# Placement of the MLP weight and bias loads within the sync engine's lookup steps

A Trainium2 kernel in raw Bass, reviewed for correctness before it was run.

## The reference

~~~python
import numpy as np
import jax
import jax.numpy as jnp
def _softmax(x, axis=-1):
    return jax.nn.softmax(x, axis=axis)
def _gelu(x):
    return jax.nn.gelu(x, approximate=True)
def _silu(x):
    return jax.nn.silu(x)
def _sigmoid(x):
    return jax.nn.sigmoid(x)
def _layernorm(x, axis=-1, eps=1e-05):
    m = jnp.mean(x, axis=axis, keepdims=True)
    v = jnp.var(x, axis=axis, keepdims=True)
    return (x - m) / jnp.sqrt(v + eps)
def _scatter_add(tgt, idx, src, axis=0):
    return tgt.at[idx].add(src)
def _segment_sum(src, seg, n):
    return jax.ops.segment_sum(src, seg, n)
kernel_name = 'mk_dlrm_tower_d1_rec_r8_5defe3'
def setup_inputs(seed: int=0):
    np.random.seed(seed)
    _w = jnp.asarray
    def _rec_inputs():
        import jax
        import jax.numpy as jnp
        _tk = jax.random.key(seed)
        ids = jnp.stack([jax.random.randint(jax.random.fold_in(_tk, 200 + f), (512,), 0, v, jnp.int32) for f, v in enumerate([125000, 12500, 1000, 12500, 12500, 1000, 12500, 12500, 1250, 1000, 12500, 1000, 1250, 1000, 1250, 12500, 1250, 12500, 1000, 1250, 1000, 1250, 1000, 1000, 1250, 1250])], axis=1)
        tbl_0 = 0.05 * jax.random.normal(jax.random.fold_in(_tk, 500 + 0), (125000, 128), jnp.float32)
        tbl_1 = 0.05 * jax.random.normal(jax.random.fold_in(_tk, 500 + 1), (12500, 128), jnp.float32)
        tbl_2 = 0.05 * jax.random.normal(jax.random.fold_in(_tk, 500 + 2), (1000, 128), jnp.float32)
        tbl_3 = 0.05 * jax.random.normal(jax.random.fold_in(_tk, 500 + 3), (12500, 128), jnp.float32)
        tbl_4 = 0.05 * jax.random.normal(jax.random.fold_in(_tk, 500 + 4), (12500, 128), jnp.float32)
        tbl_5 = 0.05 * jax.random.normal(jax.random.fold_in(_tk, 500 + 5), (1000, 128), jnp.float32)
        tbl_6 = 0.05 * jax.random.normal(jax.random.fold_in(_tk, 500 + 6), (12500, 128), jnp.float32)
        tbl_7 = 0.05 * jax.random.normal(jax.random.fold_in(_tk, 500 + 7), (12500, 128), jnp.float32)
        tbl_8 = 0.05 * jax.random.normal(jax.random.fold_in(_tk, 500 + 8), (1250, 128), jnp.float32)
        tbl_9 = 0.05 * jax.random.normal(jax.random.fold_in(_tk, 500 + 9), (1000, 128), jnp.float32)
        tbl_10 = 0.05 * jax.random.normal(jax.random.fold_in(_tk, 500 + 10), (12500, 128), jnp.float32)
        tbl_11 = 0.05 * jax.random.normal(jax.random.fold_in(_tk, 500 + 11), (1000, 128), jnp.float32)
        tbl_12 = 0.05 * jax.random.normal(jax.random.fold_in(_tk, 500 + 12), (1250, 128), jnp.float32)
        tbl_13 = 0.05 * jax.random.normal(jax.random.fold_in(_tk, 500 + 13), (1000, 128), jnp.float32)
        tbl_14 = 0.05 * jax.random.normal(jax.random.fold_in(_tk, 500 + 14), (1250, 128), jnp.float32)
        tbl_15 = 0.05 * jax.random.normal(jax.random.fold_in(_tk, 500 + 15), (12500, 128), jnp.float32)
        tbl_16 = 0.05 * jax.random.normal(jax.random.fold_in(_tk, 500 + 16), (1250, 128), jnp.float32)
        tbl_17 = 0.05 * jax.random.normal(jax.random.fold_in(_tk, 500 + 17), (12500, 128), jnp.float32)
        tbl_18 = 0.05 * jax.random.normal(jax.random.fold_in(_tk, 500 + 18), (1000, 128), jnp.float32)
        tbl_19 = 0.05 * jax.random.normal(jax.random.fold_in(_tk, 500 + 19), (1250, 128), jnp.float32)
        tbl_20 = 0.05 * jax.random.normal(jax.random.fold_in(_tk, 500 + 20), (1000, 128), jnp.float32)
        tbl_21 = 0.05 * jax.random.normal(jax.random.fold_in(_tk, 500 + 21), (1250, 128), jnp.float32)
        tbl_22 = 0.05 * jax.random.normal(jax.random.fold_in(_tk, 500 + 22), (1000, 128), jnp.float32)
        tbl_23 = 0.05 * jax.random.normal(jax.random.fold_in(_tk, 500 + 23), (1000, 128), jnp.float32)
        tbl_24 = 0.05 * jax.random.normal(jax.random.fold_in(_tk, 500 + 24), (1250, 128), jnp.float32)
        tbl_25 = 0.05 * jax.random.normal(jax.random.fold_in(_tk, 500 + 25), (1250, 128), jnp.float32)
        _rk = jax.random.fold_in(_tk, 7)
        r_bottom_output = -0.000520686 + 1.00062 * jax.random.normal(jax.random.fold_in(_rk, 101), (512, 128), jnp.float32)
        W_top1 = 0.0456912 * jax.random.normal(jax.random.fold_in(_tk, 801), (479, 512), jnp.float32)
        W_top2 = 0.0441942 * jax.random.normal(jax.random.fold_in(_tk, 802), (512, 256), jnp.float32)
        W_top3 = 0.0625 * jax.random.normal(jax.random.fold_in(_tk, 803), (256, 1), jnp.float32)
        b_top1 = jnp.zeros((512,), jnp.float32)
        b_top2 = jnp.zeros((256,), jnp.float32)
        return (r_bottom_output, ids, tbl_0, tbl_1, tbl_2, tbl_3, tbl_4, tbl_5, tbl_6, tbl_7, tbl_8, tbl_9, tbl_10, tbl_11, tbl_12, tbl_13, tbl_14, tbl_15, tbl_16, tbl_17, tbl_18, tbl_19, tbl_20, tbl_21, tbl_22, tbl_23, tbl_24, tbl_25, W_top1, b_top1, W_top2, b_top2, W_top3)
    r_bottom_output, ids, tbl_0, tbl_1, tbl_2, tbl_3, tbl_4, tbl_5, tbl_6, tbl_7, tbl_8, tbl_9, tbl_10, tbl_11, tbl_12, tbl_13, tbl_14, tbl_15, tbl_16, tbl_17, tbl_18, tbl_19, tbl_20, tbl_21, tbl_22, tbl_23, tbl_24, tbl_25, W_top1, b_top1, W_top2, b_top2, W_top3 = _rec_inputs()
    def _L0_rec_setup():
        import jax, jax.numpy as jnp
        import numpy as np
        NUM_FEATURES = 27
        _TRIU_I, _TRIU_J = np.triu_indices(NUM_FEATURES, k=1)
        key = jax.random.key(seed)
        k1, k2 = jax.random.split(key)
        bottom_output = jax.random.normal(k1, (2048, 128), dtype=jnp.float32)
        embeddings = jax.random.normal(k2, (2048, 26, 128), dtype=jnp.float32)
        return {'bottom_output': bottom_output, 'embeddings': embeddings}
    _L0_rec_all = _L0_rec_setup()
    _L0_rec_in = {k: v for k, v in _L0_rec_all.items() if k in ()}
    del _L0_rec_all
    return {'r_bottom_output': r_bottom_output, 'ids': ids, 'tbl_0': tbl_0, 'tbl_1': tbl_1, 'tbl_2': tbl_2, 'tbl_3': tbl_3, 'tbl_4': tbl_4, 'tbl_5': tbl_5, 'tbl_6': tbl_6, 'tbl_7': tbl_7, 'tbl_8': tbl_8, 'tbl_9': tbl_9, 'tbl_10': tbl_10, 'tbl_11': tbl_11, 'tbl_12': tbl_12, 'tbl_13': tbl_13, 'tbl_14': tbl_14, 'tbl_15': tbl_15, 'tbl_16': tbl_16, 'tbl_17': tbl_17, 'tbl_18': tbl_18, 'tbl_19': tbl_19, 'tbl_20': tbl_20, 'tbl_21': tbl_21, 'tbl_22': tbl_22, 'tbl_23': tbl_23, 'tbl_24': tbl_24, 'tbl_25': tbl_25, 'W_top1': W_top1, 'b_top1': b_top1, 'W_top2': W_top2, 'b_top2': b_top2, 'W_top3': W_top3}
def reference(r_bottom_output, ids, tbl_0, tbl_1, tbl_2, tbl_3, tbl_4, tbl_5, tbl_6, tbl_7, tbl_8, tbl_9, tbl_10, tbl_11, tbl_12, tbl_13, tbl_14, tbl_15, tbl_16, tbl_17, tbl_18, tbl_19, tbl_20, tbl_21, tbl_22, tbl_23, tbl_24, tbl_25, W_top1, b_top1, W_top2, b_top2, W_top3):
    import jax
    import jax.numpy as jnp
    def _L0_rec_ref(bottom_output, embeddings):
        import jax, jax.numpy as jnp
        import numpy as np
        NUM_FEATURES = 27
        _TRIU_I, _TRIU_J = np.triu_indices(NUM_FEATURES, k=1)
        all_emb = jnp.concatenate([bottom_output[:, None, :], embeddings], axis=1)
        gram = jnp.einsum('bfd,bgd->bfg', all_emb, all_emb)
        return gram[:, _TRIU_I, _TRIU_J]
    e = jnp.stack([tbl_0[ids[:, 0]], tbl_1[ids[:, 1]], tbl_2[ids[:, 2]], tbl_3[ids[:, 3]], tbl_4[ids[:, 4]], tbl_5[ids[:, 5]], tbl_6[ids[:, 6]], tbl_7[ids[:, 7]], tbl_8[ids[:, 8]], tbl_9[ids[:, 9]], tbl_10[ids[:, 10]], tbl_11[ids[:, 11]], tbl_12[ids[:, 12]], tbl_13[ids[:, 13]], tbl_14[ids[:, 14]], tbl_15[ids[:, 15]], tbl_16[ids[:, 16]], tbl_17[ids[:, 17]], tbl_18[ids[:, 18]], tbl_19[ids[:, 19]], tbl_20[ids[:, 20]], tbl_21[ids[:, 21]], tbl_22[ids[:, 22]], tbl_23[ids[:, 23]], tbl_24[ids[:, 24]], tbl_25[ids[:, 25]]], axis=1)
    z = _L0_rec_ref(r_bottom_output, e)
    z = z.reshape(z.shape[0], -1)
    h = jnp.concatenate([z, r_bottom_output], axis=1)
    h = jnp.maximum(h @ W_top1 + b_top1, 0.0)
    h = jnp.maximum(h @ W_top2 + b_top2, 0.0)
    y = h @ W_top3
    return y
_drawn_inputs = setup_inputs
def setup_inputs(seed=0):
    import zlib
    import numpy as np
    out = dict(_drawn_inputs(seed))
    spreads = {'b_top1': (0.0, 0.1), 'b_top2': (0.0, 0.1)}
    factors = {}
    for name, (base, spread) in spreads.items():
        noise = np.random.default_rng([zlib.crc32(name.encode()), seed]).standard_normal(out[name].shape)
        drawn = base * np.exp(spread * noise) if base else spread * noise
        out[name] = jnp.asarray(drawn.astype(out[name].dtype))
    for name, factor in factors.items():
        out[name] = (out[name] * factor).astype(out[name].dtype)
    return out
~~~

## The kernel before

This version passed the check below.

~~~python
from contextlib import ExitStack
import concourse.bass as bass
from concourse import mybir
FP32 = mybir.dt.float32
FP32R = mybir.dt.float32r
INT32 = mybir.dt.int32
ALU = mybir.AluOpType
ACT = mybir.ActivationFunctionType
def feature_slots(small, first_half, F):
    always = [f for f in range(1, F) if f not in small]
    return [0] + always + small[first_half:] + small[:first_half]
def triangle(F, CH):
    rows = [F - 1 - CH * m for m in range(F // CH)]
    return rows, [sum(rows[:m]) for m in range(len(rows))]
def dlrm_program(nc, bottom_t, ids, ids_t, tables, small, first_half, w1_pairs, w1_bottom, b1, W2, b2, W3, y_out):
    P = 128
    D, B = bottom_t.shape
    TABLES = len(tables)
    F = TABLES + 1
    TILES = B // P
    FS = 32
    GS = P // FS
    GROUPS = P // GS
    H1, H2 = W2.shape
    N1, N2 = H1 // P, H2 // P
    NR = 8
    Q = tables[small[0] - 1].shape[0] // NR
    assert all(tables[f - 1].shape[0] == NR * Q for f in small)
    HB = B // 2
    TH = TILES // 2
    lookups = [(0, j) for j in range(first_half)] + [(1, j) for j in range(len(small))]
    LK = len(lookups)
    half_done = [first_half - 1, LK - 1]
    def splits(q):
        return lookups[q][1] not in [j for _, j in lookups[:q]]
    def by_act(q):
        return 1 + q % 2 if splits(q) else 2
    def chunks_a(q):
        return sum(by_act(i) for i in range(q))
    def chunks_v(q):
        return NR * q - chunks_a(q)
    RA, RV = 4, 8
    RI = 4
    slots = feature_slots(small, first_half, F)
    slot_of = {f: s for s, f in enumerate(slots)}
    TU = 4
    def gathered(t):
        return slots[1:F - (first_half if t < TH else len(small))]
    def xunits(t):
        g = gathered(t)
        return [g[i:i + TU] for i in range(0, len(g), TU)]
    place = {f: k for k, f in enumerate(gathered(0))}
    GB = 4
    GU = 2 * GB
    NG = GROUPS // GU
    last = TILES - 1
    FR = 3
    CH = 3
    rows, first_row = triangle(F, CH)
    KZ = sum(rows)
    PACKS = len(rows)
    WEIGHTS = 6
    def xposes(t, u0=0, u1=F):
        return [("xpose", t, u) for u in range(u0, min(u1, len(xunits(t))))]
    def grams(t):
        return [("gram", NG * t + v) for v in range(NG)]
    def smalls(q0, q1):
        return [("small", q) for q in range(q0, q1)]
    def woven(steps, others, start=0):
        out = []
        others = list(others)
        for n, x in enumerate(steps[:-1]):
            out.append(x)
            if n >= start and others:
                out.append(others.pop(0))
        return out + others + steps[-1:]
    def named(text):
        kinds = {"s": "small", "g": "gram", "a": "layer 1", "b": "layer 2", "c": "layer 3"}
        return [("xpose", int(w[1]), int(w[2])) if w[0] == "x" else (kinds[w[0]], int(w[1:])) for w in text.split()]
    plan = woven(smalls(0, first_half), xposes(0), 2)
    plan += woven(grams(0), xposes(1, 0, 2))
    plan += named("s7 x12 s8 x13 s9 x14 a0 g4 s10 g5 s11 x20 g6 s12 b0 g7 s13 x21 s14 x22 c0 s15 x23 x24")
    plan += named("g8 x30 g9 x31 g10 g11 a1 x32 b1 x33 c1 x34 g12 g13 g14 g15 a2 b2 c2 a3 b3 c3")
    xsteps = [x for x in plan if x[0] in ("small", "xpose")]
    def copier(x):
        return "dve" if x[0] == "xpose" and x[1] and x[2] % 2 else "act"
    def copies_by(engine, x):
        return sum(copier(y) == engine for y in xsteps[:xsteps.index(x) + 1])
    def fills(x):
        return sum(y[0] != "small" for y in xsteps[:xsteps.index(x) + 1])
    ctx = ExitStack()
    with ctx:
        def sb(name, shape, dt=FP32):
            return ctx.enter_context(nc.sbuf_tensor(name, shape, dt))
        def pb(name, shape):
            return ctx.enter_context(nc.psum_tensor(name, shape, FP32))
        def sem(name):
            return ctx.enter_context(nc.semaphore(name))
        idx = sb("idx", [P, TILES, TABLES], INT32)
        ident = sb("ident", [P, P])
        row_int = sb("row_int", [P, NR], INT32)
        row = sb("row", [P, NR])
        minus_row = sb("minus_row", [P, NR])
        feat = sb("feat", [P, 2, len(gathered(0)), D])
        whole = sb("whole", [Q, 3, NR, D])
        hi = sb("hi", [Q, len(small), NR, D], FP32R)
        lo = sb("lo", [Q, len(small), NR, D], FP32R)
        ids_all = sb("ids_all", [Q, RI, HB], INT32)
        distance = sb("distance", [Q, HB])
        onehot_a = sb("onehot_a", [Q, RA, HB], FP32R)
        onehot_v = sb("onehot_v", [Q, RV, HB], FP32R)
        featT = sb("featT", [D, FR * P, FS])
        bottomT = sb("bottomT", [D, B])
        z = sb("z", [F, F, P])
        zT = sb("zT", [P, 2, CH, P])
        w1z = sb("w1z", [KZ, CH, H1])
        w1b = sb("w1b", [D, H1])
        w2 = sb("w2", [P, N1, H2])
        w3 = sb("w3", [P, N2])
        b1c = sb("b1c", [P, N1])
        b2c = sb("b2c", [P, N2])
        h1 = sb("h1", [P, N1, P])
        h2 = sb("h2", [P, N2, P])
        y = sb("y", [1, B])
        psX = [pb(f"psX{i}", [P, TU, P]) for i in range(2)]
        psG = [pb(f"psG{i}", [P, 2, 512]) for i in range(2)]
        psL = [pb(f"psL{i}", [P, 4, P]) for i in range(2)]
        idx_in = sem("idx_in")
        bottom_in = sem("bottom_in")
        rows_in = [[sem(f"rows_in_{t}_{u}") for u in range(len(xunits(t)))] for t in range(TILES)]
        whole_in = [sem(f"whole_in_{i}") for i in range(3)]
        ids_in = [sem(f"ids_in_{i}") for i in range(RI)]
        weights_in = sem("weights_in")
        ident_zeroed = sem("ident_zeroed")
        ident_made = sem("ident_made")
        row_numbered = sem("row_numbered")
        row_made = sem("row_made")
        pads_zeroed = sem("pads_zeroed")
        hi_made = sem("hi_made")
        lo_made = sem("lo_made")
        distance_made = sem("distance_made")
        onehot_a_made = sem("onehot_a_made")
        onehot_v_made = sem("onehot_v_made")
        onehot_a_used = sem("onehot_a_used")
        onehot_v_used = sem("onehot_v_used")
        xfilled = sem("xfilled")
        xcopied_a = sem("xcopied_a")
        xcopied_v = sem("xcopied_v")
        gram_done = sem("gram_done")
        zcopied_a = sem("zcopied_a")
        zcopied_v = sem("zcopied_v")
        packed = [sem(f"packed_{i}") for i in range(2)]
        packed_by_pool = sem("packed_by_pool")
        l1_done = sem("l1_done")
        h1_a = sem("h1_a")
        h1_v = sem("h1_v")
        l2_done = sem("l2_done")
        h2_a = sem("h2_a")
        h2_v = sem("h2_v")
        l3_done = sem("l3_done")
        y_made = sem("y_made")
        y_out_done = sem("y_out_done")
        xcopied = {"act": xcopied_a, "dve": xcopied_v}
        block = ctx.enter_context(nc.Block())
        def gram_block(n, s):
            v = psG[n % 2][FS * s:FS * s + F, :, 0:GB * GS * F]
            return v.rearrange("i k (g s j) -> i s j k g", g=GB, s=GS)[:, s]
        def z_block(n, s):
            b0 = GS * GU * (n % NG)
            v = z[:, :, b0:b0 + GS * GU].rearrange("i j (k g s) -> i s j k g", k=2, s=GS)
            return v[:, s]
        def tileT(t):
            b0 = P * ((t + 1) % FR)
            return featT[:, b0:b0 + P, :]
        def pack(eng, t, m, done):
            eng.dma_start(zT[first_row[m]:first_row[m] + rows[m], t % 2, :, :],
                          z[CH * m + 1:F, CH * m:CH * m + CH, :]).then_inc(done, 16)
        POOL_PACKS = 3
        @block.sync
        def _(sp):
            def load_ids(q):
                h, j = lookups[q]
                if q >= RI:
                    sp.wait_ge(onehot_a_made, chunks_a(q - RI + 1))
                    sp.wait_ge(onehot_v_made, chunks_v(q - RI + 1))
                sp.dma_start(ids_all[:, q % RI], ids_t[small[j] - 1:small[j], HB * h:HB * (h + 1)].to_broadcast([Q, HB])
                             ).then_inc(ids_in[q % RI], 16)
            def load_small(j):
                if j >= 3:
                    sp.wait_ge(lo_made, j - 2)
                sp.dma_start(whole[:, j % 3], tables[small[j] - 1].rearrange("(q r) d -> q r d", r=NR)
                             ).then_inc(whole_in[j % 3], 16)
            sp.dma_start(idx[:], ids.rearrange("(t p) f -> p t f", p=P)).then_inc(idx_in, 16)
            for j in range(2):
                load_small(j)
                load_ids(j)
            load_small(2)
            for q in range(2, RI):
                load_ids(q)
            sp.dma_start(bottomT[:], bottom_t).then_inc(bottom_in, 16)
            WEIGHT_LOADS = [
                (w1z[:], w1_pairs.rearrange("(c p) n -> p c n", c=CH)),
                (w1b[:], w1_bottom),
                (w2[:], W2.rearrange("(k p) n -> p k n", p=P)),
                (w3[:], W3.rearrange("(k p) o -> p (k o)", p=P)),
                (b1c[:], b1.rearrange("(k p) -> p k", p=P)),
                (b2c[:], b2.rearrange("(k p) -> p k", p=P)),
            ]
            def pack_tile(t):
                sp.wait_ge(zcopied_a, 2 * NG * (t + 1))
                sp.wait_ge(zcopied_v, 2 * NG * (t + 1))
                if t >= 2:
                    sp.wait_ge(l1_done, N1 * (t - 1))
                for m in range(POOL_PACKS if t == last else 0, PACKS):
                    pack(sp, t, m, packed[t % 2])
            for kind, *at in plan:
                if kind == "small":
                    q = at[0]
                    if q + 3 < LK and splits(q + 3):
                        load_small(lookups[q + 3][1])
                    if q + RI < LK:
                        load_ids(q + RI)
                    if 0 <= q - 4 < WEIGHTS:
                        with nc.allow_non_contiguous_dma(reason="a bias or a weight column over partitions"):
                            sp.dma_start(*WEIGHT_LOADS[q - 4]).then_inc(weights_in, 16)
                elif kind == "gram" and at[0] % NG == NG - 1:
                    pack_tile(at[0] // NG)
            sp.wait_ge(y_made, TILES)
            sp.dma_start(y_out.rearrange("b o -> o b"), y[0:1, :]).then_inc(y_out_done, 16)
            sp.wait_ge(y_out_done, 16)
        @block.gpsimd
        def _(pool):
            nc.gpsimd.memset(ident[:], 0.0).then_inc(ident_zeroed, 1)
            nc.gpsimd.iota(row_int[:], pattern=[[1, NR]], base=0, channel_multiplier=NR).then_inc(row_numbered, 1)
            pool.wait_ge(ident_zeroed, 1)
            nc.gpsimd.affine_select(out=ident[:], in_=ident[:], compare_op=ALU.not_equal, fill=1.0, base=0,
                                    pattern=[[-1, P]], channel_multiplier=1).then_inc(ident_made, 1)
            pool.wait_ge(idx_in, 16)
            for t in range(TILES):
                for u, unit in enumerate(xunits(t)):
                    if t >= 2:
                        pool.wait_ge(xfilled, fills(("xpose", t - 2, u)))
                    for f in unit:
                        nc.gpsimd.indirect_dma_start(
                            feat[:, t % 2, place[f], :], None, tables[f - 1],
                            bass.IndirectOffsetOnAxis(idx[:, t, f - 1:f], 0)).then_inc(rows_in[t][u], 16)
            pool.wait_ge(zcopied_a, 2 * NG * TILES)
            pool.wait_ge(zcopied_v, 2 * NG * TILES)
            pool.wait_ge(l1_done, N1 * (last - 1))
            for m in range(POOL_PACKS):
                pack(pool, last, m, packed_by_pool)
        @block.tensor
        def _(pe):
            def x_free(n):
                if n >= 2:
                    before = xsteps[n - 2]
                    pe.wait_ge(xcopied[copier(before)], copies_by(copier(before), before))
            def look_up(n, q):
                x_free(n)
                h, j = lookups[q]
                pe.wait_ge(hi_made, j + 1)
                pe.wait_ge(lo_made, j + 1)
                out = psX[n % 2][:, 0:TH, :].rearrange("d t b -> d (t b)")
                ca = by_act(q)
                for r in range(ca):
                    k = chunks_a(q) + r
                    pe.wait_ge(onehot_a_made, k + 1)
                    nc.tensor.matmul(out, hi[:, j, r, :], onehot_a[:, k % RA, :], start=(r == 0), stop=False)
                    nc.tensor.matmul(out, lo[:, j, r, :], onehot_a[:, k % RA, :], start=False, stop=False
                                     ).then_inc(onehot_a_used, 1)
                for r in range(ca, NR):
                    k = chunks_v(q) + r - ca
                    pe.wait_ge(onehot_v_made, k + 1)
                    nc.tensor.matmul(out, hi[:, j, r, :], onehot_v[:, k % RV, :], start=False, stop=False)
                    nc.tensor.matmul(out, lo[:, j, r, :], onehot_v[:, k % RV, :], start=False,
                                     stop=(r == NR - 1)).then_inc(onehot_v_used, 1)
            def transpose(n, t, u):
                x_free(n)
                pe.wait_ge(rows_in[t][u], 16 * len(xunits(t)[u]))
                for k, f in enumerate(xunits(t)[u]):
                    done = nc.tensor.transpose(psX[n % 2][:, k, :], feat[:, t % 2, place[f], :], ident[:])
                done.then_inc(xfilled, 1)
            def gram(n):
                t, v = n // NG, n % NG
                if v == 0:
                    newest = ("xpose", t, len(xunits(t)) - 1)
                    pe.wait_ge(xcopied_a, max(copies_by("act", newest),
                                              copies_by("act", ("small", half_done[t // TH]))))
                    if copies_by("dve", newest):
                        pe.wait_ge(xcopied_v, copies_by("dve", newest))
                if n == 0:
                    pe.wait_ge(pads_zeroed, 1)
                if n >= 2:
                    pe.wait_ge(zcopied_a, 2 * (n - 1))
                    pe.wait_ge(zcopied_v, 2 * (n - 1))
                for g in range(GU):
                    b = GS * (GU * v + g)
                    four = tileT(t)[:, b:b + GS, :]
                    done = nc.tensor.matmul(psG[n % 2][:, g // GB, (g % GB) * GS * F:(g % GB + 1) * GS * F],
                                            four.rearrange("d s f -> d (s f)"), four[:, :, 0:F],
                                            start=True, stop=True)
                done.then_inc(gram_done, 1)
            def layer_1(t):
                if t == 0:
                    pe.wait_ge(weights_in, 16 * WEIGHTS)
                if t >= 1:
                    pe.wait_ge(h2_v, t)
                    pe.wait_ge(y_made, t)
                mine = POOL_PACKS if t == last else 0
                pe.wait_ge(packed[t % 2], 16 * (PACKS * (t // 2 + 1) - mine))
                if mine:
                    pe.wait_ge(packed_by_pool, 16 * mine)
                h1_read = (h1_a, h1_v)
                for o in range(N1):
                    if o >= 2:
                        pe.wait_ge(h1_read[o % 2], 2 * t + o // 2)
                    out = psL[o % 2][:, o // 2, :]
                    for c in range(CH):
                        nc.tensor.matmul(out, w1z[:, c, P * o:P * (o + 1)], zT[0:KZ, t % 2, c, :],
                                         start=(c == 0), stop=False)
                    nc.tensor.matmul(out, w1b[:, P * o:P * (o + 1)], bottomT[:, P * t:P * (t + 1)],
                                     start=False, stop=True).then_inc(l1_done, 1)
            def layer_2(t):
                pe.wait_ge(h1_a, 2 * (t + 1))
                for o in range(N2):
                    for c in range(N1):
                        if (o, c) == (0, N1 - 1):
                            pe.wait_ge(h1_v, 2 * (t + 1))
                        elif (o, c) == (0, 1):
                            pe.wait_ge(h1_v, 2 * t + 1)
                        done = nc.tensor.matmul(psL[o][:, 2, :], w2[:, c, P * o:P * (o + 1)],
                                                h1[:, c, :], start=(c == 0), stop=(c == N1 - 1))
                    done.then_inc(l2_done, 1)
            def layer_3(t):
                for c, ready in enumerate((h2_a, h2_v)):
                    pe.wait_ge(ready, t + 1)
                    done = nc.tensor.matmul(psL[0][0:1, 3, :], w3[:, c:c + 1], h2[:, c, :],
                                            start=(c == 0), stop=(c == N2 - 1))
                done.then_inc(l3_done, 1)
            pe.wait_ge(ident_made, 1)
            for kind, *at in plan:
                if kind == "small":
                    look_up(xsteps.index((kind, *at)), *at)
                elif kind == "xpose":
                    transpose(xsteps.index((kind, *at)), *at)
                elif kind == "gram":
                    gram(*at)
                elif kind == "layer 1":
                    layer_1(*at)
                elif kind == "layer 2":
                    layer_2(*at)
                else:
                    layer_3(*at)
        def copy_rows(eng_copy, t, u):
            k, s0 = len(xunits(t)[u]), slot_of[xunits(t)[u][0]]
            n = xsteps.index(("xpose", t, u))
            return eng_copy(tileT(t)[:, :, s0:s0 + k],
                            psX[n % 2][:, 0:k, :].rearrange("d f b -> d b f"))
        @block.scalar
        def _(act):
            def split_high(j):
                act.wait_ge(whole_in[j % 3], 16 * (j // 3 + 1))
                nc.scalar.activation(hi[:, j], whole[:, j % 3], ACT.Copy).then_inc(hi_made, 1)
            def make_onehot(q):
                act.wait_ge(ids_in[q % RI], 16 * (q // RI + 1))
                for r in range(by_act(q)):
                    k = chunks_a(q) + r
                    if k:
                        act.wait_ge(onehot_a_made, k)
                    nc.scalar.activation(distance[:], ids_all[:, q % RI], ACT.Abs,
                                         bias=minus_row[0:Q, r:r + 1]).then_inc(distance_made, 1)
                    act.wait_ge(distance_made, k + 1)
                    if k >= RA:
                        act.wait_ge(onehot_a_used, k - RA + 1)
                    nc.scalar.activation(onehot_a[:, k % RA, :], distance[:], ACT.Relu, bias=1.0,
                                         scale=-1.0).then_inc(onehot_a_made, 1)
            def copy_looked_up(q):
                h, j = lookups[q]
                n = xsteps.index(("small", q))
                act.wait_ge(onehot_v_used, chunks_v(q + 1))
                t = TH * h
                if j == 0 and t + TH > FR:
                    act.wait_ge(gram_done, NG * (t + TH - FR))
                b0 = P * ((t + 1) % FR)
                nc.scalar.activation(featT[:, b0:b0 + HB, slot_of[small[j]]],
                                     psX[n % 2][:, 0:TH, :].rearrange("d t b -> d (t b)"),
                                     ACT.Copy).then_inc(xcopied_a, 1)
            def copy_transposed(t, u):
                n = xsteps.index(("xpose", t, u))
                act.wait_ge(xfilled, fills(("xpose", t, u)))
                if u == 0:
                    act.wait_ge(bottom_in, 16)
                    nc.scalar.activation(tileT(t)[:, :, slot_of[0]], bottomT[:, P * t:P * (t + 1)], ACT.Copy)
                copy_rows(lambda out, in_: nc.scalar.activation(out, in_, ACT.Copy), t, u).then_inc(xcopied_a, 1)
            def copy_gram(n):
                t = n // NG
                if t and n % NG == 0:
                    act.wait_ge(packed[(t - 1) % 2], 16 * PACKS * ((t + 1) // 2))
                act.wait_ge(gram_done, n + 1)
                for s in (0, 1):
                    nc.scalar.activation(z_block(n, s), gram_block(n, s), ACT.Copy).then_inc(zcopied_a, 1)
            def layer_1(t):
                if t == 0:
                    act.wait_ge(weights_in, 16 * WEIGHTS)
                for o in (0, 2):
                    act.wait_ge(l1_done, N1 * t + o + 1)
                    nc.scalar.activation(h1[:, o, :], psL[0][:, o // 2, :], ACT.Relu,
                                         bias=b1c[:, o:o + 1]).then_inc(h1_a, 1)
            def layer_2(t):
                act.wait_ge(l2_done, N2 * t + 1)
                nc.scalar.activation(h2[:, 0, :], psL[0][:, 2, :], ACT.Relu, bias=b2c[:, 0:1]).then_inc(h2_a, 1)
            def layer_3(t):
                act.wait_ge(l3_done, t + 1)
                nc.scalar.activation(y[0:1, P * t:P * (t + 1)], psL[0][0:1, 3, :], ACT.Copy).then_inc(y_made, 1)
            split_high(0)
            act.wait_ge(row_made, 2)
            make_onehot(0)
            split_high(1)
            for kind, *at in plan:
                if kind == "small":
                    q, = at
                    if q + 2 < LK and splits(q + 2):
                        split_high(lookups[q + 2][1])
                    if q + 1 < LK:
                        make_onehot(q + 1)
                    copy_looked_up(q)
                elif kind == "xpose":
                    if copier((kind, *at)) == "act":
                        copy_transposed(*at)
                elif kind == "gram":
                    copy_gram(*at)
                elif kind == "layer 1":
                    layer_1(*at)
                elif kind == "layer 2":
                    layer_2(*at)
                else:
                    layer_3(*at)
        @block.vector
        def _(dve):
            def split_low(j):
                dve.wait_ge(hi_made, j + 1)
                nc.vector.tensor_tensor(lo[:, j], whole[:, j % 3], hi[:, j], ALU.subtract).then_inc(lo_made, 1)
            def make_onehot(q, chunks):
                dve.wait_ge(ids_in[q % RI], 16 * (q // RI + 1))
                for r in chunks:
                    k = chunks_v(q) + r - by_act(q)
                    if k >= RV:
                        dve.wait_ge(onehot_v_used, k - RV + 1)
                    nc.vector.tensor_scalar(onehot_v[:, k % RV, :], ids_all[:, q % RI], row[0:Q, r:r + 1],
                                            None, ALU.is_equal).then_inc(onehot_v_made, 1)
            def prepare(q):
                if splits(q):
                    split_low(lookups[q][1])
                make_onehot(q, range(by_act(q), NR))
            def copy_transposed(t, u):
                dve.wait_ge(xfilled, fills(("xpose", t, u)))
                copy_rows(nc.vector.tensor_copy, t, u).then_inc(xcopied_v, 1)
            def copy_gram(n):
                t = n // NG
                if t and n % NG == 0:
                    dve.wait_ge(packed[(t - 1) % 2], 16 * PACKS * ((t + 1) // 2))
                dve.wait_ge(gram_done, n + 1)
                for s in (2, 3):
                    nc.vector.tensor_copy(z_block(n, s), gram_block(n, s)).then_inc(zcopied_v, 1)
            def layer_1(t):
                if t == 0:
                    dve.wait_ge(weights_in, 16 * WEIGHTS)
                for o in (1, 3):
                    dve.wait_ge(l1_done, N1 * t + o + 1)
                    nc.vector.tensor_scalar(h1[:, o, :], psL[1][:, o // 2, :], b1c[:, o:o + 1], 0.0,
                                            ALU.add, ALU.max).then_inc(h1_v, 1)
            def layer_2(t):
                dve.wait_ge(l2_done, N2 * t + 2)
                nc.vector.tensor_scalar(h2[:, 1, :], psL[1][:, 2, :], b2c[:, 1:2], 0.0,
                                        ALU.add, ALU.max).then_inc(h2_v, 1)
            dve.wait_ge(row_numbered, 1)
            nc.vector.tensor_copy(row[:], row_int[:]).then_inc(row_made, 1)
            dve.wait_ge(row_made, 1)
            nc.vector.tensor_scalar(minus_row[:], row[:], -1.0, None, ALU.mult).then_inc(row_made, 1)
            nc.vector.memset(featT[:, :, F:FS], 0.0).then_inc(pads_zeroed, 1)
            prepare(0)
            for kind, *at in plan:
                if kind == "small":
                    if at[0] + 1 < LK:
                        prepare(at[0] + 1)
                elif kind == "xpose":
                    if copier((kind, *at)) == "dve":
                        copy_transposed(*at)
                elif kind == "gram":
                    copy_gram(*at)
                elif kind == "layer 1":
                    layer_1(*at)
                elif kind == "layer 2":
                    layer_2(*at)
def kernel(**inputs):
    import numpy as _np
    import concourse.bacc as _bacc
    from concourse import mybir as _mybir
    from concourse.bass_utils import run_bass_kernel_spmd as _run
    nc = _bacc.Bacc("TRN2", target_bir_lowering=False, num_devices=1)
    F = 1 + inputs["ids"].shape[1]
    table_names = [f"tbl_{i}" for i in range(F - 1)]
    small = [f for f in range(1, F) if inputs[table_names[f - 1]].shape[0] == 1000]
    first_half = 7
    W1 = _np.asarray(inputs["W_top1"])
    slots, CH = feature_slots(small, first_half, F), 3
    rows, first_row = triangle(F, CH)
    w1_pairs = _np.zeros((CH, sum(rows), W1.shape[1]), W1.dtype)
    for i in range(F):
        for j in range(i + 1, F):
            f, g = sorted((slots[i], slots[j]))
            pair = f * (F - 1) - f * (f - 1) // 2 + g - f - 1
            w1_pairs[i % CH, first_row[i // CH] + j - (CH * (i // CH) + 1)] = W1[pair]
    laid_out = {
        "bottom_t": _np.asarray(inputs["r_bottom_output"]).T,
        "ids": inputs["ids"],
        "ids_t": _np.asarray(inputs["ids"]).T,
        "w1_pairs": w1_pairs.reshape(-1, W1.shape[1]),
        "w1_bottom": W1[F * (F - 1) // 2:],
        "b1": inputs["b_top1"], "W2": inputs["W_top2"], "b2": inputs["b_top2"], "W3": inputs["W_top3"],
        **{name: inputs[name] for name in table_names},
    }
    arrays, args = {}, {}
    for name, value in laid_out.items():
        a = _np.ascontiguousarray(value)
        arrays[f"in_{name}"] = a
        args[name] = nc.dram_tensor(f"in_{name}", a.shape, _mybir.dt.from_np(a.dtype), kind="ExternalInput").ap()
    y = nc.dram_tensor("out_y", (inputs["ids"].shape[0], 1), _mybir.dt.float32, kind="ExternalOutput").ap()
    dlrm_program(nc, args["bottom_t"], args["ids"], args["ids_t"], [args[n] for n in table_names], small, first_half,
                 args["w1_pairs"], args["w1_bottom"], args["b1"], args["W2"], args["b2"], args["W3"], y)
    r = _run(nc, [arrays], core_ids=[0])
    return r.results[0]["out_y"]
~~~

## The change

The six DMAs that bring in the top-MLP weights and biases are spread one per lookup step over the sync queue. The change starts that series at lookup 7 instead of lookup 4, so the early table, id and embedding traffic has the DMA engines to itself. The weights are first needed by layer 1 of tile 0. The destinations, the `weights_in` semaphore and its total of 96 stay as they were.

~~~diff
--- before.py
+++ after.py
@@ -219,11 +219,11 @@
                     if q + 3 < LK and splits(q + 3):
                         load_small(lookups[q + 3][1])
                     if q + RI < LK:
                         load_ids(q + RI)
-                    if 0 <= q - 4 < WEIGHTS:
+                    if 0 <= q - 7 < WEIGHTS:
                         with nc.allow_non_contiguous_dma(reason="a bias or a weight column over partitions"):
-                            sp.dma_start(*WEIGHT_LOADS[q - 4]).then_inc(weights_in, 16)
+                            sp.dma_start(*WEIGHT_LOADS[q - 7]).then_inc(weights_in, 16)
                 elif kind == "gram" and at[0] % NG == NG - 1:
                     pack_tile(at[0] // NG)
             sp.wait_ge(y_made, TILES)
             sp.dma_start(y_out.rearrange("b o -> o b"), y[0:1, :]).then_inc(y_out_done, 16)
~~~

## The check

The check is the build for the chip, then a run in the instruction-level simulator with its race detector on. The run must end, and the outputs must be finite and agree with the reference within bounds. The ways it can end:

A. it passes
B. a data race: two accesses to the same memory (SBUF, PSUM or DRAM) that nothing orders, a PSUM bank conflict among them
C. a semaphore race: a wait that different increments can meet, or an increment or clear that is not ordered with a wait and can change what the wait sees
D. deadlock or hang: instructions wait on each other for ever, whether the build finds the cycle, the simulator stops, or the run times out
E. NaN or inf turns up in an output or on the way
F. wrong values: finite, but they differ from the reference by more than the check allows
G. a read of memory that was never written or still holds another tile's data, or an access out of bounds
H. the build refuses the kernel: no space, an operand or instruction that the hardware rules do not allow, or a check of the builder such as low-precision accumulation
I. the chip stops the program with an error

## The review, before the run

**Sizes.** Nine tables have 1000 rows, so `len(small)` is 9, `LK` is 7 + 9 = 16, `NG` is 4, `RI` is 4 and `WEIGHTS` is 6. The loads are now issued at `small` steps 7 to 12; before they were issued at 4 to 9. All six are still issued in program order, because step 12 exists. If every step is reached, `weights_in` ends at 96.

**Who waits for the weights.** PE, ACT and DVE each open tile 0 of layer 1 with `wait_ge(weights_in, 16 * WEIGHTS)`, which is 96. The plan reads `s7 x12 s8 x13 s9 x14 a0 g4 s10 g5 s11 x20 g6 s12`. So `a0` stands before s10, s11 and s12 in the stream of every compute engine. Loads 0, 1 and 2 go out at s7, s8 and s9, while loads 3, 4 and 5 belong to steps after `a0`. SP has no layer step of its own, so it may run past `a0`, but only as far as its own waits allow.

**SP at s10.** `load_ids(14)` waits for `chunks_a(11)` and `chunks_v(11)`.
- The split lookups 0 to 6 give ACT 1+2+1+2+1+2+1 = 10 chunks, and each later lookup gives 2. So `chunks_a(11)` is 18 and `chunks_v(11)` is 88 − 18 = 70.
- Lookup 10's one-hots are made by ACT's `make_onehot(q + 1)` and DVE's `prepare(at[0] + 1)` at s9, before `a0`.
- Their ring waits need PE to have used only part of lookup 9 (`onehot_v_used` ≥ 62), and PE runs that lookup at s9.

SP passes, issues load 3 (`w3`), and `weights_in` reaches 64.

**SP at s11.**
- `load_small(7)` needs `lo_made` ≥ 5, which already holds with 7.
- `q + RI` is 15, below `LK`, so `load_ids(15)` runs ahead of the weight load. It executes `sp.wait_ge(onehot_a_made, chunks_a(q - RI + 1))`, that is `chunks_a(12)` = 20. It then waits for `onehot_v_made` ≥ `chunks_v(12)` = 76.
- Chunks 18 and 19 on ACT, and 70 to 75 on DVE, belong to lookup 11. They are made at s10, after `a0` in both streams.

**The cycle.** ACT stands at `a0` with `onehot_a_made` at 18, waiting for `weights_in` ≥ 96. SP stands at s11 with `weights_in` at 64, waiting for `onehot_a_made` ≥ 20. The loads of `b1c` and `b2c` sit behind that wait. DVE and PE stop on the same 96.

Nothing else increments either semaphore. Pool's DMAs are only gathers and three of the last tile's packs. Timing cannot break the cycle, because each engine runs its own stream in order, as the Trainium skill's architecture page describes. The skill's page on debugging hangs names such an unsatisfiable set of waits as a cause of hangs.

**The old placement.** Load 5 went out at s9. That step's `load_ids(13)` needs only lookup 9, made at s8, so all six loads were issued without any compute engine passing `a0`. A series starting at step 5 would still work, since its last load is at s10. Starting at step 6 already puts the last load behind the s11 wait.

**Checked and found safe.**
- Weight buffers: each is written once and read only after the full count of 96, so a later load overwrites nothing in use.
- `weights_in`: only the full sum of six DMAs is awaited, so no partial count can be mistaken for completion.
- `pack_tile(0)` on SP comes before s7, and `pack_tile(1)` at g7 comes after s12; neither adds a wait between s9 and s12.
- The `ids_all` and `whole` rings keep their old waits.
- Shapes, dtypes, PSUM banks and arithmetic are untouched. The biases are never read unwritten, because the consumers block first.

**Least trusted place.** The weight load at SP's s11, placed after `load_ids(15)`.

Chances: A 2%, B 0.5%, C 0.5%, D 96%, E 0.2%, F 0.3%, G 0.2%, H 0.2%, I 0.1%.

Forecast: D

## The result

The version deadlocked.

~~~text
DeadlockException: Deadlock detected!
simulate(): machine quiescent with 5 timeline(s) still parked — deadlock:
  core 0 I-120: parked on SemWait { wait: SyncWait { sync_type: semaphore, id: 138, ant_name: Some("onehot_a_made"), wait_mode: sem_ge_imm, wait_value: Some(20), wait_reg: None }, receive_overhead_ns: 0 }
  core 0 I-1422: parked on SemWait { wait: SyncWait { sync_type: semaphore, id: 129, ant_name: Some("weights_in"), wait_mode: sem_ge_imm, wait_value: Some(96), wait_reg: None }, receive_overhead_ns: 4 }
  core 0 I-1756: parked on SemWait { wait: SyncWait { sync_type: semaphore, id: 129, ant_name: Some("weights_in"), wait_mode: sem_ge_imm, wait_value: Some(96), wait_reg: None }, receive_overhead_ns: 11 }
  core 0 I-398: parked on SemWait { wait: SyncWait { sync_type: semaphore, id: 146, ant_name: Some("zcopied_a"), wait_mode: sem_ge_imm, wait_value: Some(32), wait_reg: None }, receive_overhead_ns: 8 }
  core 0 I-770: parked on SemWait { wait: SyncWait { sync_type: semaphore, id: 129, ant_name: Some("weights_in"), wait_mode: sem_ge_imm, wait_value: Some(96), wait_reg: None }, receive_overhead_ns: 12 }
  Core 0: SP waits for ACT, ACT waits for SP.
  Core 0: SP is stuck at I-120 (EventSemaphore, just before kernel.py:186): onehot_a_made (Sem138) is 18 and must be >= 20. ACT I-1435 (Activation, kernel.py:375) would add 1, but comes 9 instructions after I-1422, where ACT is stuck; 8 more instructions would add to it.
  Core 0: ACT is stuck at I-1422 (EventSemaphore, just before kernel.py:407): weights_in (Sem129) is 64 and must be >= 96. SP I-122 (DMACopy, kernel.py:225) would add 16, but comes 2 instructions after I-120, where SP is stuck; 1 more instruction would add to it.
  Core 0: PL is stuck at I-398 (EventSemaphore, just before kernel.py:176): zcopied_a (Sem146) is 8 and must be >= 32. ACT I-1428 (Activation, kernel.py:401) would add 1, but comes 4 instructions after I-1422, where ACT is stuck; 23 more instructions would add to it.
  Core 0: DVE is stuck at I-1756 (EventSemaphore, just before kernel.py:470): weights_in (Sem129) is 64 and must be >= 96. SP I-122 (DMACopy, kernel.py:225) would add 16, but comes 2 instructions after I-120, where SP is stuck; 1 more instruction would add to it.
  Core 0: PE is stuck at I-770 (EventSemaphore, just before kernel.py:319): weights_in (Sem129) is 64 and must be >= 96. SP I-122 (DMACopy, kernel.py:225) would add 16, but comes 2 instructions after I-120, where SP is stuck; 1 more instruction would add to it.
~~~

## The repair

A later version passed the same check. Against the failing version:

~~~diff
--- before.py
+++ after.py
@@ -79,7 +79,7 @@
         return [("xpose", int(w[1]), int(w[2])) if w[0] == "x" else (kinds[w[0]], int(w[1:])) for w in text.split()]
     plan = woven(smalls(0, first_half), xposes(0), 2)
     plan += woven(grams(0), xposes(1, 0, 2))
-    plan += named("s7 x12 s8 x13 s9 x14 a0 g4 s10 g5 s11 x20 g6 s12 b0 g7 s13 x21 s14 x22 c0 s15 x23 x24")
+    plan += named("s6 x12 s7 x13 s8 a0 s9 b0 x14 c0 g4 s10 g5 s11 x20 g6 s12 g7 s13 x21 x22 s14 x23 x24")
     plan += named("g8 x30 g9 x31 g10 g11 a1 x32 b1 x33 c1 x34 g12 g13 g14 g15 a2 b2 c2 a3 b3 c3")
     xsteps = [x for x in plan if x[0] in ("small", "xpose")]
     def copier(x):
@@ -206,6 +206,7 @@
                 (b1c[:], b1.rearrange("(k p) -> p k", p=P)),
                 (b2c[:], b2.rearrange("(k p) -> p k", p=P)),
             ]
+            WEIGHTS_AFTER = first_half - 3
             def pack_tile(t):
                 sp.wait_ge(zcopied_a, 2 * NG * (t + 1))
                 sp.wait_ge(zcopied_v, 2 * NG * (t + 1))
@@ -220,9 +221,10 @@
                         load_small(lookups[q + 3][1])
                     if q + RI < LK:
                         load_ids(q + RI)
-                    if 0 <= q - 7 < WEIGHTS:
+                    if q == WEIGHTS_AFTER:
                         with nc.allow_non_contiguous_dma(reason="a bias or a weight column over partitions"):
-                            sp.dma_start(*WEIGHT_LOADS[q - 7]).then_inc(weights_in, 16)
+                            for dst, src in WEIGHT_LOADS:
+                                sp.dma_start(dst, src).then_inc(weights_in, 16)
                 elif kind == "gram" and at[0] % NG == NG - 1:
                     pack_tile(at[0] // NG)
             sp.wait_ge(y_made, TILES)
@@ -501,7 +503,7 @@
     F = 1 + inputs["ids"].shape[1]
     table_names = [f"tbl_{i}" for i in range(F - 1)]
     small = [f for f in range(1, F) if inputs[table_names[f - 1]].shape[0] == 1000]
-    first_half = 7
+    first_half = 6
     W1 = _np.asarray(inputs["W_top1"])
     slots, CH = feature_slots(small, first_half, F), 3
     rows, first_row = triangle(F, CH)
~~~

## Which parts matter

Each of these was run through the same check:

- only the part of the repair at lines 82 to 82 (from `plan += named("s7 x12 s8 x13 s9 x14 a0 g4 s10 g5 s11 x20 g6 s12 b0 g7 `) of the failing version: was refused by the build ("ValueError: ('small', 15) is not in list /   line 252, in dlrm_program: @block.tensor /   line 347, in _: gram(*at)")
- only the part of the repair at lines 209 to 209 (from `def pack_tile(t):`) of the failing version: deadlocked, as before
- only the part of the repair at lines 504 to 504 (from `first_half = 7`) of the failing version: was refused by the build ("IndexError: list index out of range /   line 529, in kernel: dlrm_program(nc, args["bottom_t"], args["ids"], args["ids_t"], [args[n] for n in table_names], small, first_half, /   line 252, in dlrm_program: @block.tensor")
- the repair without its part at lines 82 to 82 (from `plan += named("s7 x12 s8 x13 s9 x14 a0 g4 s10 g5 s11 x20 g6 s12 b0 g7 `) of the failing version: was refused by the build ("IndexError: list index out of range /   line 531, in kernel: dlrm_program(nc, args["bottom_t"], args["ids"], args["ids_t"], [args[n] for n in table_names], small, first_half, /   line 254, in dlrm_program: @block.tensor")
- the repair without its part at lines 223 to 225 (from `if 0 <= q - 7 < WEIGHTS:`) of the failing version: deadlocked, as before
- the repair without its part at lines 504 to 504 (from `first_half = 7`) of the failing version: was refused by the build ("ValueError: ('small', 15) is not in list /   line 254, in dlrm_program: @block.tensor /   line 349, in _: gram(*at)")

## Why

**The fault.** The failing version spreads the six weight loads over SP's `small` steps 7 to 12, one per step:

`if 0 <= q - 7 < WEIGHTS:`

ACT, DVE and PE wait for all six at the start of layer 1 of tile 0, which is `a0`. There each executes `wait_ge(weights_in, 16 * WEIGHTS)`, a wait for 96. In the plan `a0` stands before s10:

`"s7 x12 s8 x13 s9 x14 a0 g4 s10 g5 s11 x20 g6 s12 ...`

SP has no work at `a0`, so it can run ahead of the compute engines, but only as far as its own waits let it.

**Order in SP.** At s11, `load_ids(q + RI)` is `load_ids(15)`, and it comes before the weight load of that step. It refills `ids_all` slot 15 % 4 = 3, which still holds the ids of lookup 11. It therefore waits for `onehot_a_made` to reach `chunks_a(12)`. Lookups 0 to 6 give ACT 1+2+1+2+1+2+1 = 10 chunks and lookups 7 to 11 give 2 each, so the value is 20. The fifth and sixth weight loads, at s11 and s12, stand after that wait.

**Order in ACT.** The wait for 96 at `a0` stands before s10, where `make_onehot(q + 1)` makes lookup 11's one-hots. When ACT reaches `a0` it has made the chunks of lookups 0 to 10, which is 18.

**The message.** SP issued loads at s7, s8, s9 and s10, so `weights_in` is 4 × 16 = 64. SP then waits for ACT to bring `onehot_a_made` from 18 to 20, and ACT waits for SP to bring `weights_in` from 64 to 96. The tool prints these values and says `SP waits for ACT, ACT waits for SP.` DVE and PE stop on the same 96. Pool's wait for `zcopied_a` ≥ 32 only follows from ACT standing still: the 8 it sees is two copies for each of tile 0's four grams.

In the version that passed, the last load was at s9. `load_ids(13)` in that step needs only lookup 9, whose one-hots are made at s8, before `a0`.

**The repair.** The cure is the condition `if q == WEIGHTS_AFTER:` with its loop, which issues all six loads in one step. `WEIGHTS_AFTER` is `first_half - 3`, so with `first_half = 6` that step is s3. `load_ids(7)` there needs only lookups 0 to 3, made by s2. All 96 increments are thus issued without any compute engine passing `a0`. This removes the cycle itself.

The runs of parts agree. The repair without its lines 223 to 225 still deadlocked, although it had the new plan and `first_half = 6`. The line that defines `WEIGHTS_AFTER` does nothing alone, but the new condition needs it.

The plan line and `first_half` are a separate change that must go together: with one and not the other, every variant run was refused by the build. They do not cure the deadlock. The new plan in fact puts `a0` earlier, after s8.

**Smallest repair.** Putting 4 back in place of 7 gives the earlier version, which passed. The new condition and `WEIGHTS_AFTER` on the old plan with `first_half = 7` would put all six loads at s4. That should also be free of the cycle, but was not run. Starting the old one-per-step series at 5 was not run either.

## On a chip

It would hang on the chip too: each engine runs its own instruction stream, and neither SP nor ACT can reach the increment the other waits for, whatever the timing. This rests on the order of the code and on the Trainium skill's page "Debugging Trainium Hangs", which gives an unsatisfiable set of semaphore waits as a cause of hangs; no chip run is shown.

## The review in hindsight

The review was right, and its cycle is the tool's cycle with the same numbers: 18 against 20, and 64 against 96. The deciding step was to place the loads against `a0` in the plan, and then to ask at each later step what SP must pass first: "`q + RI` is 15, below `LK`, so `load_ids(15)` runs ahead of the weight load." It also closed s10 by a count instead of assuming that SP stops at `a0`, which gave the exact 64.

One statement is inaccurate: "each later lookup gives 2". Lookup 14 brings in small table 7 for the first time, so `splits(14)` is true and `by_act(14)` is 1. No sum used in the argument reaches lookup 14, so nothing depended on it. The remarks on starting at step 5 or 6 follow from the code but were not run.

## What to carry to other kernels

When a load moves later in a DMA queue, list every wait that now stands before it in that queue, and find where the awaited increment is made in the other engine's stream. If that increment comes after the point where the other engine waits for the load, the two engines hang. A wait for a total over several loads depends on every one of them, so check the series up to its last trip, not only the first. A ring-refill wait in the same queue, such as the one in `load_ids`, ties a load to the progress of engines that may be waiting for it.
